# A change to a kernel

A Trainium2 kernel in raw Bass. Each change is traced through the code before it is run; then its result is given, and at the end why.

## The inputs

From the reference program:

~~~python
kernel_name = 'mk_adj_preln_d4_adj_r2_de0d44'
~~~

The reference program's inputs, by name, type and shape:

~~~text
x: float32 [2048, 256]
adj: float32 [2048, 2048]
L0_gnn_weight: float32 [256, 256]
L0_gnn_bias: float32 [256]
L2_gnn_W: float32 [256, 1024]
L2_gnn_a: float32 [4, 512, 1]
L3_gnn_weight: float32 [256, 256]
~~~

## The kernel

This version passes the check below. Parts that the changes do not touch are left out, as marked.

~~~python
from contextlib import ExitStack
import concourse.bass as bass
from concourse import mybir
F32 = mybir.dt.float32
F16 = mybir.dt.float16
ALU = mybir.AluOpType
ACT = mybir.ActivationFunctionType
AX_X = mybir.AxisListType.X
RMAX = bass.bass_isa.ReduceOp.max
P = 128
KB = 1024
ADJ_SCALE = 256.0
H_SCALE = 16.0
W_SCALE = 16.0
P_SCALE = 4096.0
LN_EPS = 1e-5
NORM_EPS = 1e-12
SLOPE = 0.01
def gnn_stack(nc, x_d, adj_d, w0_d, b0_d, w2_d, a2_d, w3_d, out_d):
    N, D = x_d.shape
    NB = N // P
    DC = D // P
    HEADS = a2_d.shape[0]
    HD = HEADS * D
    DE = D + 1
    DS = D + 2
    QB = 4
    NQ = NB // QB
    HALF = N // 2
    HBK = NB // 2
    TG = 4
    SLOTS = 6
    HALVES = 2 * NB
    XP = NB // 4
    x_rows = x_d.rearrange("(t p) d -> p t d", p=P)
    out_rows = out_d.rearrange("(t p) d -> t p d", p=P)
    adj_rows = adj_d.rearrange("(t p) n -> t p n", p=P)
    nat_dram = nc.dram_tensor("adj_parts", (NB * P, 2, N), F16, kind="Internal").ap()
    adjt_dram = nc.dram_tensor("adj_t", (NB, P, N), F32, kind="Internal").ap()
    u_dram = nc.dram_tensor("u_rows", (NB, HEADS, P), F32, kind="Internal").ap()
    with ExitStack() as ctx:
        def sb(name, shape, dt):
            return ctx.enter_context(nc.sbuf_tensor(name, shape, dt))
        def sem(name):
            return ctx.enter_context(nc.semaphore(name))
# ... lines 46 to 65 left out
        cnt = sb("cnt", [P, NB], F32)
        c_row = sb("c_row", [P, NB], F32)
        held_act = sb("held_act", [P, 2 * QB], F32)
        held = sb("held", [P, 4], F32)
# ... lines 70 to 76 left out
        ARENA = 184 * KB + 512
        arena = sb("arena", [P, ARENA // 4], F32)
        def view(off, shape, dt):
            size = 4 if dt == F32 else 2
            n = 1
            for s in shape:
                n *= s
            words = (n * size + 3) // 4
            v = arena[:, off // 4:off // 4 + words]
            if dt == F16:
                v = v.bitcast(F16)
            if len(shape) == 1:
                return v
            names = " ".join("abcd"[:len(shape)])
            return v.rearrange(f"p ({names}) -> p {names}", **{"abcd"[k]: s for k, s in enumerate(shape)})
        nat = view(0, [NB, 2, NB, P], F16)
        G0 = 128 * KB
# ... lines 94 to 107 left out
        STG = 162 * KB
        slots = [view(STG + 4 * KB * k, [HALF], F32) for k in range(5)] + [view(G0 + 12 * KB, [HALF], F32)]
        LN = 178 * KB
        ln_relu = view(LN, [2, D], F32)
        nat_max = view(LN + 2 * KB, [N], F16)
        HT = HEADS * NB * DS * 2
        H2T = 2 * HT + 48 * KB
        mask = view(0, [2, N], F16)
        inc = view(8 * KB, [2, N], F32)
        inc_nat = [view(off, [2, N], F16) for off in (24 * KB, 48 * KB)]
        inc_parts = [view(off, [2, NB, P], F16) for off in (32 * KB, 56 * KB, 88 * KB, 96 * KB, 104 * KB)]
        rows = [view(off, [N], F32) for off in (STG, STG + 8 * KB, 40 * KB)]
        a_bc = view(64 * KB, [HEADS * 2 * D], F32)
        h2_hi = view(84 * KB, [2, D], F16)
# ... lines 122 to 130 left out
        PR = 2 * HT
# ... lines 132 to 134 left out
        U = PR + 16 * KB
# ... lines 136 to 139 left out
        bat_loop = view(RING3 + 26 * KB, [2, 2 * DC, P], F16)
        ba_tail = view(PR, [QB, D], F16)
        bat_tail = view(PR + 2 * KB, [2, 2 * DC, P], F16)
        head_out = view(RING3 + 28 * KB, [QB, D], F32)
        xw = view(RING3 + 32 * KB, [NB, D], F16)
        up_t = view(RING3 + 32 * KB, [P], F32)
        dmax_rows = view(RING3 + 33 * KB, [P], F32)
        dmax_top = view(RING3 + 34 * KB, [1], F32)
        e_in = view(RING3 + 40 * KB, [QB, NB, P], F32)
        turn_l1 = [view(off, [2, QB, TG * P], F16) for off in (24 * KB, 48 * KB)]
        turn_l2 = [view(RING3 + off, [2, QB, TG * P], F16) for off in (8 * KB, 16 * KB)]
        adjt_early = [view(RING3 + 8 * KB * (k + 1), [N], F32) for k in range(2)]
        COUNTS = (1, 2, 9, 10, 11)
        FILLS = (3, 4, 11, 12, 14)
        HIGHS = (4, 7, 12, 13, 15)
        LOWS = (5, 8, 13, 14)
        AHEAD = 5
        DMA_ROWS = ()
        PE_ROWS = [t for t in range(AHEAD, NB) if t not in DMA_ROWS]
        WIDEN_AFTER = {0: (6,), 1: (7,), 3: (8,), 4: (9, 10), 5: (11,), 7: (12,), 8: (13, 14), 9: (15,)}
        SENT = ((0, 1), (1, 3), (3, 5), (5, 8), (8, 11), (11, NB))
        EARLY = 4
        E_EARLY = 8
        ACC = (3, 4, 5)
        ACC0 = (0, 2, 6, 7)
        HEAD_BANK = (4, 0)
        HT_RING = 7
        def adjt_slot(i):
            if i < 2:
                return adjt_early[i].rearrange("p (g m) -> p g m", g=QB)
            g = TG * ((i - 2) % 4)
            return e_in[:, :, g:g + TG, :].rearrange("p r j n -> p r (j n)")
        H0_BANK = (0, 1, 6)
        DINV_PIECES = ((0, 1), (1, 4), (4, 9), (9, NB))
        def row_slot(t):
            return 2 + (4 * t) // 3
        ps = ctx.enter_context(nc.psum_tensor("ps", [P, 8, 512], F32))
        def ps16(bank):
            return ps[:, bank, :].bitcast(F16)
        x_in = [sem(f"x_in{p}") for p in range(4)]
        w0_in = sem("w0_in")
        w3_in = sem("w3_in")
        w2_in = sem("w2_in")
        consts = sem("consts")
        ident_zero = sem("ident_zero")
        slot_in = [sem(f"slot_in{k}") for k in range(SLOTS)]
        rows_in = [sem(f"rows_in{k}") for k in range(3)]
        nat_sent = [sem(f"nat_sent{k}") for k in range(6)]
        bias_in = sem("bias_in")
        bias_added = sem("bias_added")
        nat_hi_done = sem("nat_hi_done")
        nat_lo_done = sem("nat_lo_done")
        deg_done = sem("deg_done")
        max_made = sem("max_made")
        ht_ones = sem("ht_ones")
        sum4 = sem("sum4")
# ... lines 196 to 214 left out
        g_lo_done = sem("g_lo_done")
        y_ps = sem("y_ps")
        y_taken = sem("y_taken")
        dl = sem("dl")
# ... lines 219 to 226 left out
        amax_neg = sem("amax_neg")
        signed = sem("signed")
        t_ps = sem("t_ps")
        part_hi_done = sem("part_hi_done")
        part_lo_done = sem("part_lo_done")
        counted = sem("counted")
        floored = sem("floored")
        filled = sem("filled")
        inc_hi_done = sem("inc_hi_done")
        inc_lo_done = sem("inc_lo_done")
# ... lines 237 to 295 left out
        def _(sp):
            def load_half(n):
                sp.dma_start(slots[n % SLOTS], adj_rows[n // 2][:, (n % 2) * HALF:(n % 2 + 1) * HALF]
                             ).then_inc(slot_in[n % SLOTS], 16)
            def load_x(p):
                sp.dma_start(x[:, XP * p:XP * p + XP, :], x_rows[:, XP * p:XP * p + XP, :]).then_inc(x_in[p], 16)
            for p in range(4):
                load_x(p)
            sp.dma_start(w0_f, w0_d.rearrange("(c p) d -> p c d", p=P)).then_inc(w0_in, 16)
            for n in range(SLOTS):
                load_half(n)
            for n in range(SLOTS, HALVES):
                sp.wait_ge(nat_lo_done, n - SLOTS + 1)
                load_half(n)
                if n == SLOTS + 4:
                    sp.dma_start(w3_f, w3_d.rearrange("(c p) d -> p c d", p=P)).then_inc(w3_in, 16)
            def load_rows(t):
                sp.dma_start(rows[t % 3], adj_rows[t]).then_inc(rows_in[t % 3], 16)
            def reload_rows(t):
                sp.wait_ge(filled, t - 2)
                load_rows(t)
            def turn_inc(t):
                sp.wait_ge(inc_lo_done, t + 1)
                for part in range(2):
                    sp.dma_start_transpose(out=inc_parts[t % AHEAD][:, part, :, :], in_=inc_nat[t % 2][:, part, :]
                                           ).then_inc(inc_in[t % AHEAD], 16)
            def turn_adj(n):
                q, g = n // TG, n % TG
                if n >= 2:
                    sp.wait_ge(wide[(n - 2) % TG], 16 * ((n - 2) // TG + 1))
                slot = (turn_l1 if q == 0 else turn_l2)[n % 2]
                for part in range(2):
                    sp.dma_start_transpose(out=slot[:, part, :, :],
                                           in_=nat_dram[TG * P * g:TG * P * (g + 1), part, QB * P * q:QB * P * (q + 1)]
                                           ).then_inc(turned[n % 2], 16)
            sp.wait_ge(nat_lo_done, HALVES)
            for t in range(2):
                load_rows(t)
            sp.wait_ge(h0_lo_done, NB)
            sp.dma_start(b0_bc, b0_d.partition_broadcast(P)).then_inc(bias_in, 16)
            for k, (lo, hi) in enumerate(SENT):
                for b in range(lo, hi):
                    sp.dma_start(nat_dram[b * P:(b + 1) * P], nat[:, b, :, :, :].rearrange("p a j n -> p a (j n)")
                                 ).then_inc(nat_sent[k], 16)
            reload_rows(3)
            reload_rows(4)
            sp.wait_ge(y_ps, 6)
            sp.wait_ge(max_made, 7)
            sp.wait_ge(nat_sent[3], 48)
            load_rows(2)
            sp.wait_ge(nat_sent[2], 32)
            turn_inc(0)
            sp.wait_ge(y_ps, 8)
            turn_inc(1)
            sp.wait_ge(y_ps, 10)
            sp.wait_ge(max_made, 11)
            sp.wait_ge(nat_sent[4], 48)
            sp.dma_start(w2_f, w2_d.rearrange("(c p) m -> p c m", p=P)).then_inc(w2_in, 16)
            sp.dma_start(a_bc, a2_d.rearrange("h e o -> (h e o)").partition_broadcast(P)
                         ).then_inc(w2_in, 16)
            sp.wait_ge(nat_sent[5], 80)
            for t in range(2, AHEAD):
                reload_rows(t + 3)
                sp.wait_ge(y_ps, 10 + t)
                turn_inc(t)
            for t in range(AHEAD + 3, 12):
                reload_rows(t)
            for k in range(5):
                sp.wait_ge(nat_sent[k], 16 * (SENT[k][1] - SENT[k][0]))
            for n in range(2):
                sp.wait_ge(inc_in[4 - n], 32)
                turn_adj(n)
            for t in range(12, NB):
                reload_rows(t)
            for n in range(2, QB):
                turn_adj(n)
            def load_e(q):
                for g in range(NB // TG):
                    sp.wait_ge(wide[g], 16 * (q + 1))
                    if q > 0:
                        sp.wait_ge(p_done, (q - 1) * HEADS * NB + (HEADS - 1) * NB + TG * (g + 1))
                    for r in range(QB):
                        sp.dma_start(e_in[:, r, TG * g:TG * g + TG, :].rearrange("p j n -> p (j n)"),
                                     adjt_dram[QB * q + r][:, TG * g * P:(TG * g + TG) * P]
                                     ).then_inc(e_loaded[g], 16)
# ... lines 381 to 395 left out
            def load_adjt(i):
                k = (i - 2) % 4
                sp.dma_start(adjt_slot(i), adjt_dram[i].rearrange("p (g m) -> p g m", g=QB)
                             ).then_inc(adjt_in[k], 16)
# ... lines 400 to 402 left out
            def store_out(t):
                sp.wait_ge(o_done, t + 1)
                sp.dma_start(out_rows[t], x[:, t, :]).then_inc(out_sent, 16)
# ... lines 406 to 414 left out
        def _(pool):
# ... lines 416 to 418 left out
            pool.wait_ge(ident_zero, 1)
            nc.gpsimd.affine_select(out=ident[:, :], in_=ident[:, :], compare_op=ALU.not_equal, fill=1.0,
                                    base=0, pattern=[[-1, P]], channel_multiplier=1).then_inc(ident_zero, 1)
            pool.wait_ge(ident_zero, 2)
# ... lines 423 to 429 left out
            pool.wait_ge(deg_copied, 1)
            for lo, hi in DINV_PIECES:
                nc.gpsimd.tensor_tensor(dinv_in[:, lo:hi], deg[:, lo:hi], neg_half[:, lo:hi], ALU.pow
                                        ).then_inc(dinv_done, 1)
            pool.wait_ge(bias_in, 16)
            for t in range(NB):
                nc.gpsimd.tensor_tensor(x[:, t, :], x[:, t, :], b0_bc, ALU.add).then_inc(bias_added, 1)
            def inverse_root1(t):
                pool.wait_ge(ve1, t + 1)
                nc.gpsimd.tensor_tensor(rstd[:, t:t + 1], var_eps[:, t:t + 1], neg_half[:, 0:1], ALU.pow
                                        ).then_inc(rs1, 1)
            def inverse_root2(t):
                pool.wait_ge(ve2, t + 1)
                nc.gpsimd.tensor_tensor(row_n[:, t % 2, 2:3], row_n[:, t % 2, 1:2], neg_half[:, 0:1], ALU.pow
                                        ).then_inc(rs2, 1)
            def inverse_count(t):
                pool.wait_ge(counted, t + 1)
                nc.gpsimd.tensor_scalar(cnt[:, t:t + 1], cnt[:, t:t + 1], NORM_EPS ** 2, None, ALU.max
                                        ).then_inc(floored, 1)
                pool.wait_ge(floored, t + 1)
                nc.gpsimd.tensor_tensor(c_row[:, t:t + 1], cnt[:, t:t + 1], neg_half[:, 0:1], ALU.pow
                                        ).then_inc(c_done, 1)
            def wide_rows(n):
                q, g = n // TG, n % TG
                return adjt_dram[QB * q:QB * (q + 1), :, TG * P * g:TG * P * (g + 1)].rearrange("r p m -> p r m")
            def turned_slot(n):
                return (turn_l1 if n < QB else turn_l2)[n % 2]
            def widen_high(n):
                pool.wait_ge(turned[n % 2], 32 * (n // 2 + 1))
                nc.gpsimd.dma_start(wide_rows(n), turned_slot(n)[:, 0, :, :]).then_inc(wide_hi, 16)
            def add_low(n):
                pool.wait_ge(wide_hi, 16 * (n + 1))
                nc.gpsimd.dma_start(wide_rows(n), turned_slot(n)[:, 1, :, :], accum_op=ALU.add
                                    ).then_inc(wide[n % TG], 16)
            for t in range(NB):
                inverse_root1(t)
                if t in COUNTS:
                    inverse_count(COUNTS.index(t))
            for t in range(NB):
                if t >= 1:
                    inverse_root2(t - 1)
                if t + 5 < NB:
                    inverse_count(t + 5)
                if t == 6:
                    widen_high(0)
                if t == 7:
                    add_low(0)
                    widen_high(1)
                if t == 8:
                    add_low(1)
                if t == 11:
                    widen_high(2)
                if t == 12:
                    add_low(2)
# ... lines 484 to 492 left out
            for group in range(NQ * HEADS - 1):
                q = group // HEADS
                pool.wait_ge(head_scaled, (group + 1) * QB)
                nc.gpsimd.dma_start(x[:, QB * q:QB * (q + 1), :], head_out[:, :, :], accum_op=ALU.add
                                    ).then_inc(head_added, 16)
                for n in WIDEN_AFTER.get(group, ()):
                    widen_high(n)
                    add_low(n)
        @block.tensor
        def _(pe):
            mm = nc.tensor.matmul
            pe.wait_ge(consts, 4)
            def turn_w3():
                pe.wait_ge(w3_signed, 1)
                for c in range(DC):
                    for oc in range(DC):
                        ins = nc.tensor.transpose(ps16(5)[:, (c * DC + oc) * P:(c * DC + oc + 1) * P],
                                                  w3_s[:, oc, c * P:(c + 1) * P], ident16[:, :])
                ins.then_inc(w3_t_ps, 1)
            def degrees(n):
                j, s = n // 2, n % 2
                pe.wait_ge(nat_lo_done, n + 1)
                for a in range(s * HBK, (s + 1) * HBK):
                    for part in range(2):
                        ins = mm(ps[:, 4, a:a + 1], nat[:, a, part, j, :], ones16[:, 0:1], start=False,
                                 stop=(j == NB - 1 and part == 1), skip_group_check=True)
                return ins
            def h0_transposes(t):
                pe.wait_ge(relu0, t + 1)
                if t >= 3:
                    pe.wait_ge(h0_lo_done, t - 2)
                for c in range(DC):
                    ins = nc.tensor.transpose(ps[:, H0_BANK[t % 3], c * P:(c + 1) * P],
                                              hrelu[:, t % 2, c * P:(c + 1) * P],
                                              ident[:, :])
                ins.then_inc(h0_t_ps, 1)
# ... lines 529 to 545 left out
            def unread(count):
                for k in range(count):
                    mm(ps[:, 7, :].rearrange("p (a n) -> p a n", a=4), ones16[:, :], nat[:, 0:4, 0, 0, :],
                       start=True, stop=True)
# ... lines 550 to 562 left out
            def layer0(t):
                if t >= 4:
                    pe.wait_ge(y_taken, t - 3)
                bank = ACC0[t % 4]
                for j in range(NB):
                    mm(ps[:, bank, 0:D], nat[:, t, 0, j, :], g_hi[:, j, :], start=(j == 0), stop=False)
                    mm(ps[:, bank, 0:D], nat[:, t, 0, j, :], g_lo[:, j, :], start=False, stop=False)
                    ins = mm(ps[:, bank, 0:D], nat[:, t, 1, j, :], g_hi[:, j, :], start=False,
                             stop=(j == NB - 1))
                ins.then_inc(y_ps, 1)
            for j in range(NB):
                pe.wait_ge(g_lo_done, j + 1)
                s, e = (j == 0), (j == NB - 1)
                for b in range(2):
# ... lines 577 to 579 left out
                    if e:
                        ins.then_inc(y_ps, 1)
            for t in range(2, NB):
                layer0(t)
            def transpose_group(t, g):
                n = 4 * PE_ROWS.index(t) + g
                if g == 0:
                    pe.wait_ge(filled, t + 1)
                if n < 3:
                    pe.wait_ge(y_taken, NB)
# ... lines 590 to 596 left out
            def products1(t, g):
                parts = inc_parts[t % AHEAD]
                bank = ACC[t % 3]
                if t in PE_ROWS:
                    pe.wait_ge(part_lo_done, 4 * PE_ROWS.index(t) + g + 1)
                elif g == 0:
                    pe.wait_ge(inc_in[t % AHEAD], 32 * (t // AHEAD + 1) if t < AHEAD else 64)
                if g == 0 and t >= 3:
                    pe.wait_ge(l1_taken, t - 2)
# ... lines 606 to 617 left out
            def h2_transposes(t):
                b = t % 2
                pe.wait_ge(h2_hi_done, t + 1)
                pe.wait_ge(h2_lo_done, t + 1)
                if t >= 1:
                    pe.wait_ge(h2_t_done, t)
                for part, src in enumerate((h2_hi, h2_lo)):
                    for c in range(DC):
                        ins = nc.tensor.transpose(ps16(6)[:, (part * DC + c) * P:(part * DC + c + 1) * P],
                                                  src[:, b, c * P:(c + 1) * P], ident16[:, :])
                ins.then_inc(h2_t_ps, 1)
            def scores(t):
                pe.wait_ge(h2_t_done, t + 1)
                n = 0
                for ha, wb in ((0, wa_hi), (0, wa_lo), (1, wa_hi)):
                    for c in range(DC):
                        ins = mm(ps[:, 7, t * 2 * HEADS:(t + 1) * 2 * HEADS],
                                 h2_t[:, ha * DC + c, t * P:(t + 1) * P], wb[:, c, :], start=(n == 0),
                                 stop=(n == 5), skip_group_check=True)
                        n += 1
                ins.then_inc(sd_ps, 1)
# ... lines 639 to 656 left out
            def ht_block(t, halves=(0, 1)):
                for half in halves:
                    k = 2 * t + half
                    if k >= HT_RING:
                        pe.wait_ge(ht_lo_done, 2 * (k - HT_RING) + 2)
                    n = 0
                    for ha, wb in ((0, w2_hi), (0, w2_lo), (1, w2_hi)):
                        for c in range(DC):
                            ins = mm(ps[:, k % HT_RING, :], h2_t[:, ha * DC + c, t * P:(t + 1) * P],
                                     wb[:, c, 512 * half:512 * half + 512], start=(n == 0), stop=(n == 5))
                            n += 1
                    ins.then_inc(ht_ps, 1)
# ... lines 669 to 730 left out
            def binary_turn(q, pair, bank, ba):
                pe.wait_ge(ba_done, QB * q + 2 * pair + 2)
                for k in range(2 * DC):
                    ins = nc.tensor.transpose(ps16(bank)[:, k * P:(k + 1) * P],
                                              ba[:, 2 * pair + k // DC, (k % DC) * P:(k % DC + 1) * P],
                                              ident16[:, :])
                ins.then_inc(ba_t_ps, 1)
            def binary_product(q, pair, bank, bat):
                pe.wait_ge(ba_t_done, 2 * q + pair + 1)
                for k in range(2 * DC):
                    ins = mm(ps[:, bank, (k // DC) * D:(k // DC + 1) * D], bat[:, pair, k, :],
                             bw_t[:, k % DC, :], start=(k % DC == 0), stop=(k % DC == DC - 1))
                ins.then_inc(xw_ps, 1)
            def quarter(q, first):
                for head in range(HEADS):
                    head_products(q, head, first)
            for q in range(NQ):
                quarter(q, q == 0)
            def layer3_products(i, blocks):
                k, bank = (4 + i) % 8, 4 + i % 4
                for j in blocks:
                    mm(ps[:, bank, 0:D], at3[:, k, 0, j, :], xw[:, j, :], start=(j == 0), stop=False)
                    ins = mm(ps[:, bank, 0:D], at3[:, k, 1, j, :], xw[:, j, :], start=False, stop=(j == NB - 1))
                return ins
# ... lines 755 to 777 left out
        def _(act):
            copy = ACT.Copy
            def adj_high(n):
                j, s = n // 2, n % 2
                act.wait_ge(slot_in[n % SLOTS], 16 * (n // SLOTS + 1))
                nc.scalar.activation(nat[:, s * HBK:(s + 1) * HBK, 0, j, :],
                                     slots[n % SLOTS].rearrange("p (a n) -> p a n", a=HBK), copy,
                                     scale=ADJ_SCALE).then_inc(nat_hi_done, 1)
            def h0_relu(t):
                if t % XP == 0:
                    act.wait_ge(shift_done, t // XP + 1)
                    act.wait_ge(rstd_done, t // XP + 1)
                if t >= 2:
                    act.wait_ge(h0_t_ps, t - 1)
                nc.scalar.activation(hrelu[:, t % 2, :], x[:, t, :], ACT.Relu, bias=neg_shift[:, t:t + 1],
                                     scale=rstd[:, t:t + 1]).then_inc(relu0, 1)
            def h0_high(t):
                act.wait_ge(h0_t_ps, t + 1)
                if t >= 3:
                    act.wait_ge(hw_ps, t - 2)
                nc.scalar.activation(h0_t[:, t % 3, 0:DC, :].rearrange("p a n -> p (a n)"),
                                     ps[:, H0_BANK[t % 3], 0:D], copy).then_inc(h0_hi_done, 1)
            def hw_copy(t):
                act.wait_ge(hw_ps, t + 1)
                nc.scalar.activation(hw[:, t, :], ps[:, 2 + t % 2, 0:D], copy,
                                     scale=1.0 / (H_SCALE * W_SCALE)).then_inc(hw_done, 1)
# ... lines 804 to 821 left out
            for t in range(NB):
                for piece, (lo, hi) in enumerate(DINV_PIECES):
                    if t == lo:
                        act.wait_ge(dinv_done, piece + 1)
                nc.scalar.activation(g_hi[:, t, :], hw[:, t, :], copy,
                                     scale=dinv_in[:, t:t + 1]).then_inc(g_hi_done, 1)
            def h1_high(t):
                act.wait_ge(relu1, t + 1)
                act.wait_ge(rs1, t + 1)
                nc.scalar.activation(h1_hi[:, t, 0:D], ln_relu[:, t % 2, :], copy, scale=rstd[:, t:t + 1]
                                     ).then_inc(h1_hi_done, 1)
            def inc_high(t):
                act.wait_ge(filled, t + 1)
                if t == 0:
                    act.wait_ge(y_ps, 4)
                    act.wait_ge(nat_sent[2], 32)
                elif t == 1:
                    act.wait_ge(y_ps, 7)
                    act.wait_ge(max_made, 8)
                    act.wait_ge(nat_sent[3], 48)
                else:
                    act.wait_ge(inc_in[t - 2], 32)
                nc.scalar.activation(inc_nat[t % 2][:, 0, :], inc[:, t % 2, :], copy, scale=ADJ_SCALE
                                     ).then_inc(inc_hi_done, 1)
            def h2_high(t):
                b = t % 2
                act.wait_ge(relu2, t + 1)
                act.wait_ge(rs2, t + 1)
                nc.scalar.activation(h2_hi[:, b, :], h2_relu[:, b, :], copy, scale=row_n[:, b, 2:3]
                                     ).then_inc(h2_hi_done, 1)
            def h2_turned(t):
                act.wait_ge(h2_t_ps, t + 1)
                nc.scalar.activation(h2_t[:, :, t * P:(t + 1) * P],
                                     ps16(6)[:, 0:2 * DC * P].rearrange("p (a n) -> p a n", a=2 * DC), copy
                                     ).then_inc(h2_t_done, 1)
            def part_high(t, g):
                n = 4 * PE_ROWS.index(t) + g
                act.wait_ge(t_ps, n + 1)
                if g == 0:
                    act.wait_ge(l1_ps, t - AHEAD + 1)
                nc.scalar.activation(inc_parts[t % AHEAD][:, 0, TG * g:TG * g + TG, :].rearrange("p j n -> p (j n)"),
                                     ps[:, n % 3, :], copy, scale=ADJ_SCALE).then_inc(part_hi_done, 1)
            def sign(t):
                act.wait_ge(rows_in[t % 3], 16 * (t // 3 + 1))
                if t == 0:
                    act.wait_ge(y_ps, 1)
                    act.wait_ge(max_made, 2)
                    act.wait_ge(nat_sent[0], 16)
                if t >= 2:
                    act.wait_ge(filled, t - 1)
                nc.scalar.activation(mask[:, t % 2, :], rows[t % 3], ACT.Sign).then_inc(signed, 1)
            def count(t):
                act.wait_ge(signed, t + 1)
                nc.scalar.activation(mask[:, t % 2, :], mask[:, t % 2, :], ACT.Relu, accum_out=cnt[:, t:t + 1]
                                     ).then_inc(counted, 1)
            for t in range(NB):
                h1_high(t)
                if t in COUNTS:
                    sign(COUNTS.index(t))
                    count(COUNTS.index(t))
                if t in HIGHS:
                    inc_high(HIGHS.index(t))
            act.wait_ge(nat_sent[5], 80)
            for t in range(NB):
                more = t + 3 in PE_ROWS
                if more:
                    part_high(t + 3, 0)
                if t + 5 < NB:
                    sign(t + 5)
                if more:
                    part_high(t + 3, 1)
                if t >= 2:
                    h2_turned(t - 2)
                if more:
                    part_high(t + 3, 2)
                if t >= 1:
                    h2_high(t - 1)
                if more:
                    part_high(t + 3, 3)
                if t + 5 < NB:
                    count(t + 5)
                if t == 0:
                    act.wait_ge(w2_in, 32)
                    act.wait_ge(y_ps, NB)
                    nc.scalar.activation(w2_hi, w2_f, copy, scale=W_SCALE).then_inc(w2_hi_done, 1)
            def exp_adj(q, j):
                if j % TG == 0:
                    act.wait_ge(e_loaded[j // TG], 16 * QB * (q + 1))
                nc.scalar.activation(e_in[:, :, j, :], e_in[:, :, j, :], ACT.Exp, bias=amax[:, 2:3],
                                     scale=1.0 / ADJ_SCALE
                                     ).then_inc(e_exp, 1)
            h2_turned(NB - 2)
# ... lines 914 to 925 left out
            def ht_high(t):
                for h in range(HEADS):
                    act.wait_ge(ht_ps, 2 * t + h // 2 + 1)
                    nc.scalar.activation(ht_hi[:, h, t, 0:D],
                                         ps[:, (2 * t + h // 2) % HT_RING, (h % 2) * D:(h % 2 + 1) * D], copy,
                                         scale=vp_j[:, t, h:h + 1]).then_inc(ht_hi_done, 1)
# ... lines 932 to 938 left out
            def first_high(j):
                act.wait_ge(p_done, j + 1)
                nc.scalar.activation(p_hi[:, j, :], prob[:, j, :], copy).then_inc(p_hi_done, 1)
# ... lines 942 to 950 left out
            def scale_head(group, b, r):
                if r == 0:
                    act.wait_ge(inv_done, group + 1)
                    if group > 0:
                        act.wait_ge(head_added, 16 * group)
                nc.scalar.activation(head_out[:, r, :], ps[:, HEAD_BANK[b] + r, 0:D], copy,
                                     scale=inv_l[:, b, r:r + 1]).then_inc(head_scaled, 1)
            def hold(r, k):
                nc.scalar.activation(held_act[:, 2 * r + k:2 * r + k + 1], neg_half[:, 0:1], copy)
            def binary_input(part, q, r, ba):
                t = QB * q + r
                n = 3 * t
                if part == 1:
                    if q < NQ - 1:
                        act.wait_ge(head_added, 16 * (q + 1) * HEADS)
                    else:
                        act.wait_ge(head_scaled, NQ * HEADS * QB - QB + r + 1)
                    nc.scalar.activation(ba[:, r, :], x[:, t, :], copy, scale=-1.0 / D,
                                         accum_out=neg_mean[:, r:r + 1]).then_inc(ba_chain, 1)
                elif part == 2:
                    act.wait_ge(ba_chain, 2 * t + 1)
                    hold(r, 0)
                    nc.scalar.activation(ba[:, r, :], x[:, t, :], ACT.Sign, bias=neg_mean[:, r:r + 1]
                                         ).then_inc(ba_chain, 1)
                else:
                    act.wait_ge(ba_chain, 2 * t + 2)
                    hold(r, 1)
                    nc.scalar.activation(ba[:, r, :], ba[:, r, :], ACT.Relu).then_inc(ba_done, 1)
            def binary_turned(q, pair, bat, bank=0):
                act.wait_ge(ba_t_ps, 2 * q + pair + 1)
                nc.scalar.activation(bat[:, pair, :, :].rearrange("p k n -> p (k n)"),
                                     ps16(bank + pair)[:, 0:2 * DC * P], copy).then_inc(ba_t_done, 1)
            def binary_out(q, pair, bank=2):
                act.wait_ge(xw_ps, 2 * q + pair + 1)
                nc.scalar.activation(xw[:, QB * q + 2 * pair:QB * q + 2 * pair + 2, :].rearrange("p t d -> p (t d)"),
                                     ps[:, bank + pair, :], copy, scale=1.0 / ADJ_SCALE).then_inc(xw_done, 1)
            def at3_high(i, part, parts=4):
                k = (4 + i) % 8
                if part == 0:
                    if i < 2:
                        act.wait_ge(adjt_in[4 + i], 16)
                        if i == 1:
                            act.wait_ge(at3_lo_done, 1)
                    else:
                        act.wait_ge(adjt_in[(i - 2) % 4], 16 * ((i - 2) // 4 + 1))
                    if i == 2:
# ... lines 997 to 1061 left out
        def _(dve):
            v = nc.vector
            made = [0]
            def hold(k):
                v.memset(held[:, k:k + 1], 0.0)
            def link(ins):
                made[0] += 1
                ins.then_inc(dv, 1)
                dve.wait_ge(dv, made[0])
            def sign_w3():
                dve.wait_ge(w3_in, 16)
                link(v.tensor_scalar(w3_s, w3_f, 0.0, None, ALU.is_lt))
                v.scalar_tensor_tensor(w3_s, w3_f, 0.0, w3_s, ALU.is_gt, ALU.subtract).then_inc(w3_signed, 1)
            def x_stats(p):
                dve.wait_ge(x_in[p], 16)
                for t in range(XP * p, XP * p + XP):
                    ins = v.bn_stats(stats[:, t, :], x[:, t, :])
                link(ins)
                for t in range(XP * p, XP * p + XP):
                    ins = v.bn_aggr(mean_var[:, t, :], stats[:, t, :])
                link(ins)
                v.tensor_scalar(var_eps[:, XP * p:XP * p + XP], mean_var[:, XP * p:XP * p + XP, 1], LN_EPS,
                                H_SCALE ** -2, ALU.add, ALU.mult).then_inc(stats_done, 1)
            def x_shift(p):
                dve.wait_ge(rstd_done, p + 1)
                v.scalar_tensor_tensor(neg_shift[:, XP * p:XP * p + XP], mean_var[:, XP * p:XP * p + XP, 0], -1.0,
                                       rstd[:, XP * p:XP * p + XP], ALU.mult, ALU.mult).then_inc(shift_done, 1)
            def adj_low(n):
                j, s = n // 2, n % 2
                dve.wait_ge(nat_hi_done, n + 1)
                v.scalar_tensor_tensor(nat[:, s * HBK:(s + 1) * HBK, 1, j, :],
                                       slots[n % SLOTS].rearrange("p (a n) -> p a n", a=HBK), ADJ_SCALE,
                                       nat[:, s * HBK:(s + 1) * HBK, 0, j, :], ALU.mult, ALU.subtract
                                       ).then_inc(nat_lo_done, 1)
            def h0_low(t):
                dve.wait_ge(h0_hi_done, t + 1)
                v.tensor_tensor(h0_t[:, t % 3, DC:2 * DC, :].rearrange("p a n -> p (a n)"),
                                ps[:, H0_BANK[t % 3], 0:D],
                                h0_t[:, t % 3, 0:DC, :].rearrange("p a n -> p (a n)"), ALU.subtract
                                ).then_inc(h0_lo_done, 1)
# ... lines 1102 to 1128 left out
            v.memset(h1_hi[:, :, D:DE], H_SCALE).then_inc(ones_col, 1)
            v.memset(nat_max, 0.0).then_inc(max_made, 1)
            CHAIN0 = 2
            def h1_low(t, b):
                dve.wait_ge(h1_hi_done, t + 1)
                v.scalar_tensor_tensor(h1_lo[:, t, :], ln_relu[:, b, :], rstd[:, bass.ds(t, 1)],
                                       h1_hi[:, t, 0:D], ALU.mult, ALU.subtract).then_inc(h1_lo_done, 1)
            def maxima(t):
                dve.wait_ge(max_made, t + 1)
                v.tensor_tensor(nat_max, nat_max, nat[:, t, 0, :, :].rearrange("p a n -> p (a n)"), ALU.max
                                ).then_inc(max_made, 1)
            def layer0(t):
                b = t % 2
                dve.wait_ge(bias_added, t + 1)
                dve.wait_ge(y_ps, t + 1)
                v.scalar_tensor_tensor(x[:, t, :], ps[:, ACC0[t % 4], 0:D], dinv_out[:, t:t + 1], x[:, t, :],
                                       ALU.mult, ALU.add).then_inc(y_taken, 1)
# ... lines 1146 to 1156 left out
                v.tensor_scalar(ln_relu[:, b, :], x[:, t, :], mean_var[:, b, 0:1], 0.0, ALU.subtract,
                                ALU.max).then_inc(relu1, 1)
            def w2_a(c, heads):
                for h in heads:
                    for side in range(2):
                        k = side * HEADS + h
                        v.tensor_tensor_reduce(wa_junk[:, 2 * (h % 2) + side, :], w2_f[:, c, h * D:(h + 1) * D],
                                               a_bc[:, (2 * h + side) * D:(2 * h + side + 1) * D],
                                               W_SCALE, 0.0, ALU.mult, ALU.add, wa[:, c, k:k + 1]
                                               ).then_inc(wa_part, 1)
            def w2_a_parts():
                dve.wait_ge(wa_part, 4 * HEADS)
                link(v.tensor_copy(wa_hi[:, :, :], wa[:, :, :]))
                v.tensor_tensor(wa_lo[:, :, :], wa[:, :, :], wa_hi[:, :, :], ALU.subtract).then_inc(wa_done, 1)
            def fill(t):
                dve.wait_ge(c_done, t + 1)
                if t < 2:
                    dve.wait_ge(nat_sent[1], 32)
                if t - 2 in PE_ROWS:
                    dve.wait_ge(t_ps, 4 * PE_ROWS.index(t - 2) + 4)
                v.scalar_tensor_tensor(inc[:, t % 2, :], mask[:, t % 2, :], c_row[:, t:t + 1], rows[t % 3],
                                       ALU.mult, ALU.add).then_inc(filled, 1)
            def part_low(t, g):
                n = 4 * PE_ROWS.index(t) + g
                dve.wait_ge(part_hi_done, n + 1)
                v.scalar_tensor_tensor(inc_parts[t % AHEAD][:, 1, TG * g:TG * g + TG, :].rearrange("p j n -> p (j n)"),
                                       ps[:, n % 3, :], ADJ_SCALE,
                                       inc_parts[t % AHEAD][:, 0, TG * g:TG * g + TG, :].rearrange("p j n -> p (j n)"),
                                       ALU.mult, ALU.subtract).then_inc(part_lo_done, 1)
            def inc_low(t):
                dve.wait_ge(inc_hi_done, t + 1)
                v.scalar_tensor_tensor(inc_nat[t % 2][:, 1, :], inc[:, t % 2, :], ADJ_SCALE, inc_nat[t % 2][:, 0, :],
                                       ALU.mult, ALU.subtract).then_inc(inc_lo_done, 1)
            for t in range(NB):
                maxima(t)
                layer0(t)
                if t in FILLS:
                    fill(FILLS.index(t))
                if t in LOWS:
                    inc_low(LOWS.index(t))
            h1_low(NB - 1, 1)
            CHAIN1 = 3
            def after(t, k, ins):
                ins.then_inc(dm, 1)
                dve.wait_ge(dm, CHAIN1 * t + k)
            def row_sums(t):
                rn = row_n[:, t % 2, :]
                bank = ACC[t % 3]
                dve.wait_ge(l1_ps, t + 1)
                after(t, 1, v.reciprocal(rn[:, 0:1], ps[:, bank, D:DE]))
                v.scalar_tensor_tensor(x[:, t, :], ps[:, bank, 0:D], rn[:, 0:1], x[:, t, :],
                                       ALU.mult, ALU.add).then_inc(l1_taken, 1)
            def row_norm(t):
                b = t % 2
                rn = row_n[:, b, :]
                dve.wait_ge(l1_taken, t + 1)
                hold(0 + 2 * b)
                after(t, 2, v.bn_stats(stats[:, b, :], x[:, t, :]))
                hold(1 + 2 * b)
                after(t, 3, v.bn_aggr(mean_var[:, b, :], stats[:, b, :]))
                v.tensor_scalar(rn[:, 1:2], mean_var[:, b, 1:2], LN_EPS, H_SCALE ** -2, ALU.add, ALU.mult
                                ).then_inc(ve2, 1)
                v.tensor_scalar(h2_relu[:, b, :], x[:, t, :], mean_var[:, b, 0:1], 0.0, ALU.subtract, ALU.max
                                ).then_inc(relu2, 1)
            def h2_low(t):
                b = t % 2
                dve.wait_ge(h2_hi_done, t + 1)
                if t >= 2:
                    dve.wait_ge(h2_t_ps, t - 1)
                v.scalar_tensor_tensor(h2_lo[:, b, :], h2_relu[:, b, :], row_n[:, b, 2:3], h2_hi[:, b, :],
                                       ALU.mult, ALU.subtract).then_inc(h2_lo_done, 1)
            for t in range(NB):
                more = t + 3 in PE_ROWS
                if t >= 1:
                    row_sums(t - 1)
                if more:
                    part_low(t + 3, 0)
                if t >= 1:
                    row_norm(t - 1)
                if more:
                    part_low(t + 3, 1)
                if t == 0:
                    inc_low(4)
                if AHEAD <= t + 4 < NB:
                    fill(t + 4)
                if more:
                    part_low(t + 3, 2)
                    part_low(t + 3, 3)
                if t >= 1:
                    h2_low(t - 1)
                if 1 <= t <= 4:
                    if t == 1:
                        dve.wait_ge(w2_in, 32)
                    w2_a((t - 1) // 2, (2 * ((t - 1) % 2), 2 * ((t - 1) % 2) + 1))
                if t == 5:
                    w2_a_parts()
# ... lines 1253 to 1258 left out
                if t == 12:
                    dve.wait_ge(max_made, NB + 1)
                    v.tensor_reduce(amax[:, 0:1], nat_max, AX_X, ALU.max).then_inc(amax_part, 1)
            row_sums(NB - 1)
            row_norm(NB - 1)
            h2_low(NB - 1)
            dve.wait_ge(sd_ps, NB)
            link(v.tensor_scalar(sd[:, :, :].rearrange("p t k -> p (t k)"), ps[:, 7, 0:2 * HEADS * NB],
                                 1.0 / (H_SCALE * W_SCALE), None, ALU.mult))
            v.tensor_reduce(dmax[:, :], sd[:, :, HEADS:2 * HEADS].rearrange("p t h -> p h t"), AX_X, ALU.max
                            ).then_inc(dmax_part, 1)
            dve.wait_ge(dmax_t_ps, 1)
            link(v.tensor_reduce(dmax_top[0:HEADS, :], ps[0:HEADS, 7, 256:256 + P], AX_X, ALU.max))
            v.tensor_copy(dmax_rows[0:HEADS, :], dmax_top[0:HEADS, :].broadcast_to([HEADS, P])).then_inc(dmax_spread, 1)
            dve.wait_ge(dmax_all, 1)
            dmax_bc = ps[:, 7:8, 384:384 + HEADS].broadcast_to([P, NB, HEADS])
            v.tensor_tensor(w_j[:, :, :], sd[:, :, HEADS:2 * HEADS], dmax_bc, ALU.subtract).then_inc(d_shift, 1)
            link(v.tensor_tensor(up_i[:, :, :], sd[:, :, 0:HEADS], dmax_bc, ALU.add))
            v.tensor_scalar(up_i[:, :, :], up_i[:, :, :], 0.0, None, ALU.max).then_inc(up_arg, 1)
            dve.wait_ge(exps, 3)
            v.tensor_scalar(up_i[:, :, :], up_i[:, :, :], P_SCALE, None, ALU.mult).then_inc(scaled_u, 1)
# ... lines 1280 to 1286 left out
            def numerators(q, h, j, step):
                if h == 0:
                    dve.wait_ge(e_exp, NB * q + j + 1)
                v.scalar_tensor_tensor(prob[:, j % 4, :].rearrange("p (r n) -> p r n", r=QB),
                                       u_bc[:, h, q * (QB * P):(q + 1) * (QB * P)
                                            ].rearrange("p (r n) -> p r n", r=QB),
                                       w_j[:, j, h:h + 1], e_in[:, :, j, :], ALU.max, ALU.mult).then_inc(p_done, 1)
            def low_part(j, step):
                dve.wait_ge(p_hi_done, step + 1)
                v.tensor_tensor(p_lo[:, j % 4, :], prob[:, j % 4, :], p_hi[:, j % 4, :], ALU.subtract
                                ).then_inc(p_lo_done, 1)
            def ht_low(t):
                for h in range(HEADS):
                    if h % 2 == 0:
                        dve.wait_ge(ht_hi_done, HEADS * t + h + 2)
                    v.scalar_tensor_tensor(ht_lo[:, h, t, 0:D],
                                           ps[:, (2 * t + h // 2) % HT_RING, (h % 2) * D:(h % 2 + 1) * D],
                                           vp_j[:, t, h:h + 1], ht_hi[:, h, t, 0:D],
                                           ALU.mult, ALU.subtract).then_inc(ht_lo_done, 1)
# ... lines 1306 to 1323 left out
            def head_inverse(group, b):
                dve.wait_ge(p_used, (group + 1) * NB)
                v.tensor_scalar(inv_l[:, b, :], ps[:, HEAD_BANK[b]:HEAD_BANK[b] + QB, D], float(HEADS), None, ALU.mult
                                ).then_inc(sum4, 1)
                dve.wait_ge(sum4, group + 1)
                v.reciprocal(inv_l[:, b, :], inv_l[:, b, :]).then_inc(inv_done, 1)
            def at3_low(i, part, parts=4):
                k = (4 + i) % 8
                if part == 0:
                    dve.wait_ge(at3_hi_done, i + 1)
                high = at3[:, k, 0, :, :].rearrange("p (g j) n -> p g (j n)", g=QB)
                low = at3[:, k, 1, :, :].rearrange("p (g j) n -> p g (j n)", g=QB)
                source = adjt_slot(i)
                if parts > 1:
                    high, low, source = high[:, part, :], low[:, part, :], source[:, part, :]
                ins = v.tensor_tensor(low, source, high, ALU.subtract)
                if part == parts - 1:
                    ins.then_inc(at3_lo_done, 1)
# ... lines 1342 to 1366 left out
            def layer3_out(t):
                dve.wait_ge(o_ps, t + 1)
                v.scalar_tensor_tensor(x[:, t, :], ps[:, 4 + t % 4, 0:D], 0.0, x[:, t, :], ALU.max, ALU.add
                                       ).then_inc(o_done, 1)
# ... lines 1371 to 1377 left out
_INS = ["x", "adj", "L0_gnn_weight", "L0_gnn_bias", "L2_gnn_W", "L2_gnn_a", "L3_gnn_weight"]
_OUT = ((2048, 256), "float32")
def kernel(**inputs):
# ... lines 1381 to 1386 left out
    for name in _INS:
        a = _np.ascontiguousarray(inputs[name])
        arrays[f"in_{name}_dram"] = a
        args.append(nc.dram_tensor(f"in_{name}_dram", a.shape, _mybir.dt.from_np(a.dtype),
                                   kind="ExternalInput").ap())
    args.append(nc.dram_tensor("out_dram", _OUT[0], _mybir.dt.from_np(_np.dtype(_OUT[1])),
# ... lines 1393 to 1397 left out
~~~

## The check

Each version is built for the chip and then run in the instruction-level simulator with its race detector on. The run must end, and the outputs must be finite and agree with the reference within bounds. A version can fail by a data race, a semaphore race, a deadlock, NaN or inf, wrong values, a read of memory that it has not written, or a refusal by the build. The simulator fills memory that was never written with NaN and refuses most reads of bytes that still belong to an earlier tile.

## Change 1, to the kernel above

~~~diff
--- before.py
+++ after.py
@@ -149,14 +149,14 @@
         turn_l1 = [view(off, [2, QB, TG * P], F16) for off in (24 * KB, 48 * KB)]
         turn_l2 = [view(RING3 + off, [2, QB, TG * P], F16) for off in (8 * KB, 16 * KB)]
         adjt_early = [view(RING3 + 8 * KB * (k + 1), [N], F32) for k in range(2)]
-        COUNTS = (1, 2, 9, 10, 11)
-        FILLS = (3, 4, 11, 12, 14)
-        HIGHS = (4, 7, 12, 13, 15)
-        LOWS = (5, 8, 13, 14)
+        COUNTS = (1, 2, 6, 8, 10, 12, 14)
+        FILLS = (3, 4, 7, 9, 11, 13)
+        HIGHS = (4, 7, 9, 11, 13)
+        LOWS = (5, 8, 10, 12, 14)
         AHEAD = 5
         DMA_ROWS = ()
         PE_ROWS = [t for t in range(AHEAD, NB) if t not in DMA_ROWS]
-        WIDEN_AFTER = {0: (6,), 1: (7,), 3: (8,), 4: (9, 10), 5: (11,), 7: (12,), 8: (13, 14), 9: (15,)}
+        WIDEN_AFTER = {n - 6: (n,) for n in range(6, 16)}
         SENT = ((0, 1), (1, 3), (3, 5), (5, 8), (8, 11), (11, NB))
         EARLY = 4
         E_EARLY = 8
@@ -171,6 +171,12 @@
             return e_in[:, :, g:g + TG, :].rearrange("p r j n -> p r (j n)")
         H0_BANK = (0, 1, 6)
         DINV_PIECES = ((0, 1), (1, 4), (4, 9), (9, NB))
+        def inc_slot(t):
+            return t % 2 if t < 4 else (t - 2) % 3
+        def inc_use(t):
+            return sum(inc_slot(k) == inc_slot(t) for k in range(t + 1))
+        def inc_last(t):
+            return max(k for k in range(t) if inc_slot(k) == inc_slot(t))
         def row_slot(t):
             return 2 + (4 * t) // 3
         ps = ctx.enter_context(nc.psum_tensor("ps", [P, 8, 512], F32))
@@ -310,9 +316,9 @@
                 if n == SLOTS + 4:
                     sp.dma_start(w3_f, w3_d.rearrange("(c p) d -> p c d", p=P)).then_inc(w3_in, 16)
             def load_rows(t):
-                sp.dma_start(rows[t % 3], adj_rows[t]).then_inc(rows_in[t % 3], 16)
+                sp.dma_start(rows[inc_slot(t)], adj_rows[t]).then_inc(rows_in[inc_slot(t)], 16)
             def reload_rows(t):
-                sp.wait_ge(filled, t - 2)
+                sp.wait_ge(filled, inc_last(t) + 1)
                 load_rows(t)
             def turn_inc(t):
                 sp.wait_ge(inc_lo_done, t + 1)
@@ -333,32 +339,41 @@
                 load_rows(t)
             sp.wait_ge(h0_lo_done, NB)
             sp.dma_start(b0_bc, b0_d.partition_broadcast(P)).then_inc(bias_in, 16)
-            for k, (lo, hi) in enumerate(SENT):
+            def send_nat(k):
+                lo, hi = SENT[k]
                 for b in range(lo, hi):
                     sp.dma_start(nat_dram[b * P:(b + 1) * P], nat[:, b, :, :, :].rearrange("p a j n -> p a (j n)")
                                  ).then_inc(nat_sent[k], 16)
+            for k in range(4):
+                send_nat(k)
+            reload_rows(2)
             reload_rows(3)
-            reload_rows(4)
+            send_nat(4)
             sp.wait_ge(y_ps, 6)
             sp.wait_ge(max_made, 7)
             sp.wait_ge(nat_sent[3], 48)
-            load_rows(2)
+            load_rows(4)
             sp.wait_ge(nat_sent[2], 32)
             turn_inc(0)
+            send_nat(5)
+            reload_rows(5)
             sp.wait_ge(y_ps, 8)
             turn_inc(1)
-            sp.wait_ge(y_ps, 10)
+            reload_rows(6)
+            sp.wait_ge(y_ps, 12)
+            sp.wait_ge(nat_sent[5], 80)
+            turn_inc(2)
             sp.wait_ge(max_made, 11)
             sp.wait_ge(nat_sent[4], 48)
             sp.dma_start(w2_f, w2_d.rearrange("(c p) m -> p c m", p=P)).then_inc(w2_in, 16)
             sp.dma_start(a_bc, a2_d.rearrange("h e o -> (h e o)").partition_broadcast(P)
                          ).then_inc(w2_in, 16)
-            sp.wait_ge(nat_sent[5], 80)
-            for t in range(2, AHEAD):
-                reload_rows(t + 3)
-                sp.wait_ge(y_ps, 10 + t)
-                turn_inc(t)
-            for t in range(AHEAD + 3, 12):
+            reload_rows(7)
+            sp.wait_ge(y_ps, 13)
+            turn_inc(3)
+            sp.wait_ge(y_ps, 14)
+            turn_inc(4)
+            for t in range(8, 12):
                 reload_rows(t)
             for k in range(5):
                 sp.wait_ge(nat_sent[k], 16 * (SENT[k][1] - SENT[k][0]))
@@ -463,12 +478,12 @@
                                     ).then_inc(wide[n % TG], 16)
             for t in range(NB):
                 inverse_root1(t)
-                if t in COUNTS:
-                    inverse_count(COUNTS.index(t))
+                if t - 1 in COUNTS:
+                    inverse_count(COUNTS.index(t - 1))
             for t in range(NB):
                 if t >= 1:
                     inverse_root2(t - 1)
-                if t + 5 < NB:
+                if 2 <= t and t + 5 < NB:
                     inverse_count(t + 5)
                 if t == 6:
                     widen_high(0)
@@ -862,14 +877,14 @@
                 nc.scalar.activation(inc_parts[t % AHEAD][:, 0, TG * g:TG * g + TG, :].rearrange("p j n -> p (j n)"),
                                      ps[:, n % 3, :], copy, scale=ADJ_SCALE).then_inc(part_hi_done, 1)
             def sign(t):
-                act.wait_ge(rows_in[t % 3], 16 * (t // 3 + 1))
+                act.wait_ge(rows_in[inc_slot(t)], 16 * inc_use(t))
                 if t == 0:
                     act.wait_ge(y_ps, 1)
                     act.wait_ge(max_made, 2)
                     act.wait_ge(nat_sent[0], 16)
                 if t >= 2:
                     act.wait_ge(filled, t - 1)
-                nc.scalar.activation(mask[:, t % 2, :], rows[t % 3], ACT.Sign).then_inc(signed, 1)
+                nc.scalar.activation(mask[:, t % 2, :], rows[inc_slot(t)], ACT.Sign).then_inc(signed, 1)
             def count(t):
                 act.wait_ge(signed, t + 1)
                 nc.scalar.activation(mask[:, t % 2, :], mask[:, t % 2, :], ACT.Relu, accum_out=cnt[:, t:t + 1]
@@ -886,7 +901,7 @@
                 more = t + 3 in PE_ROWS
                 if more:
                     part_high(t + 3, 0)
-                if t + 5 < NB:
+                if 2 <= t and t + 5 < NB:
                     sign(t + 5)
                 if more:
                     part_high(t + 3, 1)
@@ -898,7 +913,7 @@
                     h2_high(t - 1)
                 if more:
                     part_high(t + 3, 3)
-                if t + 5 < NB:
+                if 2 <= t and t + 5 < NB:
                     count(t + 5)
                 if t == 0:
                     act.wait_ge(w2_in, 32)
@@ -1174,7 +1189,7 @@
                     dve.wait_ge(nat_sent[1], 32)
                 if t - 2 in PE_ROWS:
                     dve.wait_ge(t_ps, 4 * PE_ROWS.index(t - 2) + 4)
-                v.scalar_tensor_tensor(inc[:, t % 2, :], mask[:, t % 2, :], c_row[:, t:t + 1], rows[t % 3],
+                v.scalar_tensor_tensor(inc[:, t % 2, :], mask[:, t % 2, :], c_row[:, t:t + 1], rows[inc_slot(t)],
                                        ALU.mult, ALU.add).then_inc(filled, 1)
             def part_low(t, g):
                 n = 4 * PE_ROWS.index(t) + g
@@ -1235,9 +1250,9 @@
                     row_norm(t - 1)
                 if more:
                     part_low(t + 3, 1)
-                if t == 0:
-                    inc_low(4)
-                if AHEAD <= t + 4 < NB:
+                if t == 1:
+                    fill(6)
+                if 3 <= t and t + 4 < NB:
                     fill(t + 4)
                 if more:
                     part_low(t + 3, 2)
~~~

### Trace

1. The hunks, in order.
- The schedule tuples `COUNTS`, `FILLS`, `HIGHS` and `LOWS` grow or move earlier; `WIDEN_AFTER` becomes one block per group for n = 6..15.
- `inc_slot`, `inc_use` and `inc_last` are added, giving the row-to-slot map of `rows` and `rows_in`.
- `load_rows` and `reload_rows` use the map.
- SP: `send_nat(4)`, `send_nat(5)`, the row reloads and `turn_inc(0..4)` are interleaved anew; `turn_inc(2)` moves ahead of the w2 loads.
- Pool: `inverse_count(k)` runs one iteration after `COUNTS[k]`; the second loop starts at count 7.
- ACT: `sign` uses the map; the second loop's `sign`/`count` start at 7.
- DVE: `fill` reads `rows[inc_slot(t)]`; `inc_low(4)` leaves the second loop; `fill(6)` is at t=1, and `fill(t + 4)` runs from t=3.

2. Slot map. t = 0..15 gives 0,1,0,1,2,0,1,2,0,1,2,0,1,2,0,1. `inc_use` for t=0,2,5,8 is 1,2,3,4, so the ACT waits on `rows_in[0]` are 16, 32, 48, 64. Does a second load of one slot start before the earlier wait has passed? `reload_rows(2)` waits `filled` ≥ 1, and fill(0) needs sign(0) through `counted` and `c_done`. `reload_rows(5)` waits `filled` ≥ 3, the last use being row 2. Row 15: last use 12, `filled` ≥ 13. Each `rows_in` increment stays behind the reader of the previous one, so no semaphore race arises here.

3. Bytes under `nat`. `nat[:, t]` is 2·16·128·2 = 8 KiB, at 8t KiB, with the high part in its first 4 KiB. So `mask` (0) lies on row 0, `inc` (8–24) on rows 1 and 2, `inc_nat` on rows 3 and 6, `rows[2]` (40) on row 5, and `inc_parts` on rows 4, 7, 11, 12, 13. `a_bc` lies on row 8.

4. `load_rows(4)` is the first write of `rows[2]`, over nat row 5. Its waits are `y_ps` 6, `max_made` 7 and `nat_sent[3]` 48. `max_made` is 1 after the memset and t+2 after `maxima(t)`, so 7 covers maxima(5). SENT[3] = (5, 8) is three DMAs, 48. Covered.

5. Could the first loop deadlock? Count 0: ACT t=1, Pool t=2 (needs `ve1` 3), fill(0) on DVE t=3. Count 2: sign on ACT t=6, Pool t=7 after `ve1` 8, which DVE layer0(7) should supply before fill(2) at t=7. Count 5: ACT t=12, Pool t=13, fill(5) at DVE t=13. Count 6: ACT t=14 needs `filled` 5 (DVE t=11), Pool t=15, fill(6) in the second DVE loop. Each producer stands ahead of its consumer. The exact place of the `ve1` increment is left out, but it belongs to layer0, ahead of the fill. No cycle is visible.

6. Reuse of `inc[t % 2]`. fill(2) at t=7 follows inc_low(0) at t=5; fill(3) at 9 follows inc_low(1) at 8; fill(4) at 11 follows inc_low(2) at 10; fill(5) at 13 follows inc_low(3) at 12; fill(6) follows inc_low(4) at 14. Each inc_low waits `inc_hi_done`, so the ACT reader is finished too. fill(7) waits `t_ps` 4, the transposes of row 5. Clean.

7. `inc_nat`. inc_high(0) at ACT t=4 has `filled` 1, which is behind maxima(3), plus `y_ps` 4 and `nat_sent[2]` 32. inc_high(1) has `max_made` 8 (maxima(6)), `y_ps` 7 and `nat_sent[3]`. Later ones wait `inc_in[t - 2]` 32. Clean.

8. `turn_inc(0)` writes nat row 4: `y_ps` 6, `max_made` 7 and `nat_sent[2]` cover it. `turn_inc(1)` writes row 7: `y_ps` 8, `nat_sent[3]`, and `inc_lo_done` 2, which comes at DVE t=8 after maxima(8). Covered.

9. `turn_inc(2)` writes `inc_parts[2]`, 88–96 KiB, nat row 11. From layer 0 on, row 11 has three readers: PE `layer0(11)`, the send to DRAM, and DVE `maxima(11)`. `sp.wait_ge(y_ps, 12)` covers the PE and `sp.wait_ge(nat_sent[5], 80)` covers the send. What covers `maxima(11)`? The remaining wait is `sp.wait_ge(inc_lo_done, t + 1)`, value 3. With `LOWS = (5, 8, 10, 12, 14)`, inc_low(2) runs at DVE t=10, after maxima(10) and before maxima(11). Before the change it ran at t=13, which put maxima(11) in front.

10. Does another chain supply the order? PE layer0(11) waits only `y_taken` ≥ 8, so `y_ps` 12 can come while DVE is near iteration 8. The SP waits before this point reach `max_made` 7 and `filled` 4; fill(3) is at t=9. `sp.wait_ge(max_made, 11)` stands after `turn_inc(2)` and means only maxima(9). inc_high(2) on ACT is at t=9 and gives nothing later. So `maxima(11)`, reading `nat[:, 11, 0, :, :]` at 88–92 KiB, is unordered with the transposing DMA writing `inc_parts[2][:, 0]` at the same bytes. DVE starts that read immediately after the increment that releases SP. The other direction is open as well: if DVE stalls, the transposed data enters `nat_max`.

11. Remaining turns. `turn_inc(3)` on row 12: inc_lo_done 4 at t=12 follows maxima(12), and `y_ps` 13 covers the PE. `turn_inc(4)` on row 13: t=14, `y_ps` 14. The w2 loads: `max_made` 11, `y_ps` ≥ 12 and `nat_sent[4]` 48 cover row 8 under `a_bc`; the offset of `w2_f` is left out. Only row 11 is open.

12. `WIDEN_AFTER`. Block 9 moves from group 4 to 3, and block 13 from group 8 to 7. The SP calls of `turn_adj` for those blocks are left out, so a stall there cannot be decided. They come after the point in step 9.

13. Weighing. The overlap in step 9 rests on printed lines and needs no particular timing to be unordered. It is met in the first phase, before any hidden tail line matters. The forecast is that the race detector reports SP's transpose into `inc_parts[2]` against DVE's read of nat row 11.

Verdict before the run: it fails with a data race (chance of passing: 6 in 100).

### Result

The version failed with a data race.

~~~text
RaceCondition: Single-core race (core 0)
WRITE(arena) without proper synchronization with prior op READ(arena) which is DVE instruction #217, but this WRITE is only synchronized with DVE instructions through #216. The current op is SDMA packets on HWDGE queue of SP (qSPDynamicHW) engines 0,1,2,3,4,5,6,7,8,9,10,11,12,13,14,15 (#66 on engine 0).
Prior Instruction I-10370 : DVE TensorTensor wait:S[max_made]>=12 out=[dt.float16@arena_set+92160:[[94464, 128], [1, 2048]]] in=[dt.float16@arena_set+92160:[[94464, 128], [1, 2048]], dt.float16@arena_set+45056:[[94464, 128], [1, 2048]]] op=AluOpType.max  update:S[max_made]++1
Current Instruction I-160 :  SP DmaTransposeAnt wait:S[inc_lo_done]>=3 out=[dt.float16@arena_set+45056:[[94464, 128], [128, 16], [1, 128]]] in=[dt.float16@arena_set+12288:[[94464, 128], [1, 2048]]] tile_src_rows=16 tile_src_cols=128  update:S[inc_in2]+=16
~~~

## Trying a fix

Steps 9 and 10 found it: the write into `inc_in2` is `turn_inc(2)`, and DVE instruction #217 at byte 45056·2 is `maxima(11)`. Its `max_made` update makes 13, so SP must wait for 13 before the transpose; the later 11 then becomes redundant.

~~~diff
--- before.py
+++ after.py
@@ -363,6 +363,6 @@
             sp.wait_ge(y_ps, 12)
             sp.wait_ge(nat_sent[5], 80)
+            sp.wait_ge(max_made, 13)
             turn_inc(2)
-            sp.wait_ge(max_made, 11)
             sp.wait_ge(nat_sent[4], 48)
             sp.dma_start(w2_f, w2_d.rearrange("(c p) m -> p c m", p=P)).then_inc(w2_in, 16)
~~~

`max_made` 13 comes only after `maxima(11)`, and 13 also covers the 11 that the w2 loads need. The added wait is the new deadlock risk: DVE reaches t=11 with rows up to 4 already loaded and `turn_inc(0)` and `turn_inc(1)` issued, and `inc_high(4)`, which needs `turn_inc(2)`, comes later at t=13. Rows 12 and 13 are ordered by `inc_lo_done`. The earlier `WIDEN_AFTER` blocks depend partly on lines left out and may still hide a fault. Chance of passing: 82 in 100.

The patched version passed the check.

The run confirms that waiting for `max_made` 13 orders the transpose behind the last DVE reader of row 11, and no deadlock showed; it was not run on a chip. This cures the fault: `turn_inc(2)` waits for the last DVE reader of row 11 and for no later DVE instruction. The w2 loads, which need only 11, now follow `maxima(11)` as well, because SP issues them after `turn_inc(2)`. The change's tuples stay. No other printed turn needs mending. The text before the patch calls the transpose a write into `inc_in2`; that is the semaphore which the transpose raises, and the bytes written are those of `inc_parts[2]`.

## Why change 1 failed

A wait on a semaphore orders the waiter behind the increment it counts and what is ordered before that increment, and not behind the next instruction of the same engine. The code settles this: `inc_lo_done` 3 covers DVE work up to `inc_low(2)`. Before the change, `LOWS = (5, 8, 13, 14)` ran `inc_low(2)` at t=13, which supplied the order unstated.

A chip lacks this order too: the DMA could replace row 11 before DVE reads it and change `nat_max`. Whether it wins the race, and whether a changed maximum spoils the output, is not run; the uses of `amax` are partly left out.

The trace in hindsight. Step 9 decided it, by asking what covers `maxima(11)`, and step 10 ruled out the other chains; the message confirms both. Step 12 lists blocks 9 and 13, though 8 and 12 move as well; its doubt about a stall rests on left-out `turn_adj` calls. Step 5 leans on the left-out place of the `ve1` increment, and step 11 leaves the offset of `w2_f` open. The failing run does not settle these; the patched version keeps the same tuples and passed, so no stall showed in the simulator.

To carry over. When a change moves a producer earlier in one engine's loop, list each buffer that another queue writes or reads after waiting on that producer's semaphore, and check that every conflicting access on that engine that must come first still precedes the increment, or is ordered ahead by another wait.
